# A change to a kernel

A Trainium2 kernel in raw Bass. Each change is traced through the code before it is run; then its result is given, and at the end why.

## The inputs

The reference program's inputs, by name, type and shape:

~~~text
x: float32 [128, 64, 512]
itok_B_1_198: int32 [128]
L0_cond_weights: float32 [200, 64, 64]
L0_ffn_W1: float32 [2048, 512]
L0_ffn_b1: float32 [2048]
L0_ffn_W2: float32 [512, 2048]
L0_ffn_b2: float32 [512]
~~~

## The kernel

This version passes the check below. Parts that the changes do not touch are left out, as marked.

~~~python
import concourse.bass as bass
from concourse import mybir
from concourse.alu_op_type import AluOpType as ALU
from contextlib import ExitStack
FP32 = mybir.dt.float32
FP16 = mybir.dt.float16
I32 = mybir.dt.int32
I16 = mybir.dt.int16
ACT = mybir.ActivationFunctionType
AX = mybir.AxisListType
RMAX = bass.bass_isa.ReduceOp.max
RADD = bass.bass_isa.ReduceOp.add
P = 128
def build(nc, x, cond, wcond, W1, b1, W2, b2, out):
    B, C, T = x.shape
    S = wcond.shape[0]
    H = W1.shape[0]
    ROWS = B * C
    R = 512
    NB = ROWS // R
    RT = R // P
    KT = T // P
    HT = H // P
    WCH = 4
    HC = HT // WCH
    LOADS = 8
    HL = HT // LOADS
# ... lines 28 to 39 stand in the diff
    x_v = x.rearrange("b c t -> (b c) t").rearrange("(n p) t -> p n t", p=P)
    x_cbt = x.rearrange("b c t -> c b t")
    out_v = out.rearrange("b c t -> (b c) t").rearrange("(n p) t -> p n t", p=P)
    w_rows = wcond.rearrange("s c d -> (s c) d")
    W1_v = W1.rearrange("(j p) t -> p j t", p=P)
    W2_v = W2.rearrange("(n p) h -> p n h", p=P)
    ctx = ExitStack()
    with ctx:
        def sb(name, shape, dt):
            return ctx.enter_context(nc.sbuf_tensor(name, shape, dt))
        def pb(name, shape, dt):
            return ctx.enter_context(nc.psum_tensor(name, shape, dt))
        def sem(name):
            return ctx.enter_context(nc.semaphore(name))
        NY = NB - 2
        y = sb("y", [P, NY, RT, T], FP32)
        yx = sb("yx", [P, RT, T], FP32)
        yc = sb("yc", [P, RT, T], FP32)
        wts = sb("wts", [P, 2 * KT * H + 2 * HT * R], FP16)
        T1T = wts[:, 0:KT * H].rearrange("p (k h) -> p k h", k=KT)
        T2T = wts[:, KT * H:2 * KT * H].rearrange("p (j n) -> p j n", j=HT)
# ... lines 61 to 63 left out
        b2b = sb("b2b", [P, T], FP32)
        wg = sb("wg", [P, BB, C], FP32)
        ws = sb("ws", [P, 2, BB, C], FP16)
# ... lines 67 to 77 stand in the diff
        ymax = sb("ymax", [P, NB * RT], FP32)
        ALL = slice(0, 2)
        CUT = {0: [(slice(m, m + 1), slice(n, n + 1)) for m in (0, 1) for n in (0, 1)],
# ... lines 81 to 95 left out
        csp = yc[:, :, :].bitcast(FP16).rearrange("p r t -> p (r t)")\
# ... lines 97 to 100 left out
        w1s = y[:, 4:8, :, :].rearrange("p s r t -> p (s r) t")
        w2s = y[:, 8:12, :, :].rearrange("p s r t -> p (s r t)").rearrange("p (n h) -> p n h", n=RT)
        pos1 = f16(y[:, 12:14, :, :]).rearrange("p (j t) -> p j t", j=HT)
        mask1 = hsp[:, 0, :, :]
        tern2 = f16(y[:, 0:2, :, :]).rearrange("p (n h) -> p n h", n=RT)
        neg2 = f16(y[:, 2:4, :, :]).rearrange("p (n h) -> p n h", n=RT)
        dump_v = y[:, 12, :, :].rearrange("p r t -> p (r t)")
# ... lines 108 to 114 stand in the diff
        t1_rows = T1T.rearrange("p k h -> p (k h)").bitcast(FP32).rearrange("p (m n w t) -> p w m n t", m=2, n=2, t=T)
        rest = wts[:, KT * H:].bitcast(FP32)
        parts = rest.rearrange("p (w m n t) -> p w m n t", w=3, m=4, n=2)
# ... lines 118 to 129 left out
        idt = xs[:, 0, 0:2 * B].bitcast(I32)
        slots = iter(range(128))
        def stat(n=1):
# ... lines 133 to 148 stand in the diff
        ascale, yscale = stat(), stat()
        ym, ymr, qs, qi = stat(), stat(), stat(), stat()
        magp, zero, first_gelu = stat(), stat(), stat()
        ps = pb("ps", [P, HB + 4, T], FP32)
# ... lines 153 to 181 stand in the diff
        c_made, c_copied = sem("c_made"), sem("c_copied")
        cmax_part, cmax_all = sem("cmax_part"), sem("cmax_all")
        cscale_ready, hscale_ready = sem("cscale_ready"), sem("hscale_ready")
        chi_made, c_split = sem("chi_made"), sem("c_split")
        h_summed, g_made, hhi_made, h_split = sem("h_summed"), sem("g_made"), sem("hhi_made"), sem("h_split")
        quarters_used = sem("quarters_used")
        y_moved = sem("y_moved")
        y_summed, y_stored, y_maxed = sem("y_summed"), sem("y_stored"), sem("y_maxed")
        dve_step = sem("dve_step")
        ymax_part, ymax_all, q_ready = sem("ymax_part"), sem("ymax_all"), sem("q_ready")
        xt_loaded = [sem(f"xt_loaded{b}") for b in range(NB)]
        xt_half_loaded = {b: [sem(f"xt_half_loaded{b}_{m}") for m in (0, 1)] for b in xhalf}
        eighth_used = sem("eighth_used")
        q_rounded_vector, q_rounded, o_made = sem("q_rounded_vector"), sem("q_rounded"), sem("o_made")
        o_stored = sem("o_stored")
# ... lines 197 to 219 stand in the diff
            def transfers(b, m, n):
                cut = [slice(i, i + 1) for i in range(m.start, m.stop)] if b in APART else [m]
                return [(slice(b * RT + 2 * c.start + n.start, b * RT + 2 * (c.stop - 1) + n.stop), x_piece(b, c, n), n) for c in cut]
# ... lines 223 to 256 left out
            stores = 0
            for i, (b, m, n) in enumerate(PIECES):
                sp.wait_ge(o_made, i + 1)
                for rows, source, cols in transfers(b, m, n):
                    sp.dma_start(rows_of(out_v, rows, cols), source).then_inc(o_stored, 16)
                    stores += 1
                if i == LAST_OF[b] and b < NB - XS:
                    load_tail(b + XS)
# ... lines 265 to 317 stand in the diff
                all_max_c(i + 1)
                gather(i + 2, columns)
                for h in range(2):
                    all_max(xw_part, 2 * i + 1 + h, xwr, xw, xw_all)
            block_step(0, idx[:, 2 * BB:3 * BB])
            with pool.Fori(1, NB - 2) as i:
                pool.wait_ge(x_split, 2 * i)
                block_step(i, idx[:, bass.ds((i + 2) * BB, BB)])
            all_max_c(NB - 1)
            pool.wait_ge(ymax_part, 1)
# ... lines 328 to 361 stand in the diff
                last.then_inc(h_summed, 1)
            def second(b, r, wait_bank=True):
                if wait_bank:
                    pe.wait_ge(y_stored, RT * b + r - 1)
                for j in range(HT):
                    if r == 0:
                        pe.wait_ge(h_split, HT * b + j + 1)
                    for a in range(2):
                        last = nc.tensor.matmul(psY[:, r % 2, :], hsp[:, a, j, r * P:(r + 1) * P], T2T[:, j, :],
# ... lines 371 to 381 stand in the diff
                for q, piece in enumerate(pieces):
                    for m, (part, factor) in enumerate(piece):
                        last = nc.tensor.matmul(psY[:, n % 2, q * P:(q + 1) * P], part, factor[:, :],
# ... lines 385 to 391 stand in the diff
                pe.wait_ge(t2_made, j // HC + 1)
# ... lines 393 to 429 stand in the diff
                    first(i + 1, j)
            block_step(0, True)
            with pe.Fori(1, NB - 1) as i:
                block_step(i, False)
            def last_second(r, j, last):
                for a in range(2):
                    ins = nc.tensor.matmul(psEnd[1][:, r, :], hsp[:, a, j, r * P:(r + 1) * P], T2T[:, j, :],
# ... lines 437 to 443 stand in the diff
                    ins = last_second(r, j, False)
                if j % (HT // 4) == HT // 4 - 1:
                    ins.then_inc(quarters_used, 1)
            LATE = HT - 2
            def finish(r, from_j):
                for j in range(from_j, HT):
                    if r == 0:
                        pe.wait_ge(h_split, HT * (NB - 1) + j + 1)
                    ins = last_second(r, j, j == HT - 1)
# ... lines 453 to 455 left out
            for r in (2, 3):
                for j in range(3 * HT // 4, LATE):
                    ins = last_second(r, j, False)
            ins.then_inc(eighth_used, 1)
            finish(2, LATE)
# ... lines 461 to 474 stand in the diff
                nc.scalar.activation(xs[:, js, :], xd, ACT.Copy, scale=sxw[:, 0:1])
# ... lines 476 to 482 stand in the diff
                act.wait_ge(h_summed, HT * b + j + 1)
                if wait_slot:
                    act.wait_ge(h_split, HT * b + j - HB + 1)
                nc.scalar.activation(g[:, j % HB, :], psH[:, j % HB, :], ACT.Gelu, bias=b1t[:, j:j + 1],
                                     scale=ascale).then_inc(g_made, 1)
# ... lines 488 to 496 stand in the diff
                        high_h(b, j - 1)
                    beside(j)
                high_h(b, HT - 1)
            def store1(j):
                act.wait_ge(w_turned, j + 1)
                nc.scalar.activation(T1T[:, :, j * P:(j + 1) * P],
                                     psY[:, j % 2, :].rearrange("p (k h) -> p k h", k=KT), ACT.Copy).then_inc(w_stored, 1)
            def store2(j):
                act.wait_ge(w_turned, HT + j + 1)
# ... lines 506 to 515 stand in the diff
                dump = T2T[:, c * HC:(c + 1) * HC, :]
# ... lines 517 to 552 stand in the diff
                hidden(i + 1, lambda j: high_x(2 * i + 1, 1) if j == 5 and not last else None)
            block_step(0, first_block=True)
            with act.Fori(1, NB - 2) as i:
                block_step(i)
            block_step(NB - 2, last=True)
            act.wait_ge(y_stored, RT * (NB - 1))
            nc.scalar.activation(psEnd[0], yx[:, :, :], ACT.Copy).then_inc(y_moved, 1)
# ... lines 560 to 565 left out
        def _(dve):
            steps = [0]
            def link(ins):
                steps[0] += 1
                ins.then_inc(dve_step, 1)
                dve.wait_ge(dve_step, steps[0])
# ... lines 572 to 583 stand in the diff
                nc.vector.tensor_scalar(s_c, rc, TOP, None, ALU.mult).then_inc(cscale_ready, 1)
            def scale_h(b, lk):
# ... lines 586 to 589 left out
                nc.vector.tensor_scalar(s_h, rh, TOP, None, ALU.mult)
                nc.vector.tensor_scalar(ascale, pc, 1.0 / TOP, alpha1, ALU.mult, ALU.mult).then_inc(hscale_ready, 1)
# ... lines 592 to 598 stand in the diff
                                                   in1=csp[:, 0, k, :].rearrange("p k r -> p (k r)"),
                                                   op0=ALU.mult, op1=ALU.subtract).then_inc(c_split, 1)
            def low_h(b, j):
                dve.wait_ge(hhi_made, HT * b + j + 1)
                nc.vector.scalar_tensor_tensor(out=hsp[:, 1, j, :], in0=g[:, j % HB, :], scalar=s_h,
                                               in1=hsp[:, 0, j, :], op0=ALU.mult, op1=ALU.subtract).then_inc(h_split, 1)
# ... lines 605 to 608 left out
            def max_y(b, r, tile_y, slot, wait_last=True):
                dve.wait_ge(y_stored, RT * b + r + 1)
                if wait_last:
                    dve.wait_ge(y_maxed, RT * b + r)
                nc.vector.tensor_reduce(slot, tile_y, AX.X, ALU.max, apply_absolute_value=True).then_inc(y_maxed, 1)
            def ternary2(c):
                hc = slice(c * HC * P, (c + 1) * HC * P)
# ... lines 616 to 624 stand in the diff
                    .then_inc(xw_part, 1)
            def scale_xw(n, half, lk):
# ... lines 627 to 630 left out
                nc.vector.tensor_scalar(sxw, rxw, TOP, None, ALU.mult).then_inc(xscale_ready, 1)
# ... lines 632 to 634 left out
            def low_x(n, half):
# ... lines 636 to 641 left out
                nc.vector.scalar_tensor_tensor(out=low, in0=flat(xd[C:P, :, :]), scalar=sxw[C:P, 0:1], in1=low,
                                               op0=ALU.mult, op1=ALU.subtract)
# ... lines 644 to 681 stand in the diff
                                               apply_absolute_value=True)
            dve.wait_ge(relu_summed, WCH)
            nc.vector.tensor_reduce(rs1s, rs1, AX.X, ALU.add).then_inc(sum1_part, 1)
            dve.wait_ge(n1_counted, 1)
            nc.vector.tensor_reduce(n1, psN, AX.X, ALU.add).then_inc(n_read, 1)
            dve.wait_ge(n_read, 1)
            link(nc.vector.tensor_scalar(n1c, n1, 1.0, None, ALU.max))
            link(nc.vector.reciprocal(n1c, n1c))
            dve.wait_ge(sum1_all, 1)
# ... lines 691 to 696 stand in the diff
                last = max_w2(n)
                if n >= 2:
                    low_h(0, n - 2)
            link(last)
            nc.vector.tensor_reduce(mx2, wm2, AX.X, ALU.max).then_inc(max2_part, 1)
# ... lines 702 to 709 left out
            dve.wait_ge(w_turned, HT)
            dve.wait_ge(t2_made, WCH)
# ... lines 712 to 724 stand in the diff
                store_y(i, 0, tile_y(0))
                max_y(i, 0, tile_y(0), slot(0), wait_last=not first_block)
# ... lines 727 to 757 left out
            with dve.Fori(1, NY) as i:
                done = [0]
# ... lines 760 to 816 left out
~~~

## The check

Each version is built for the chip and then run in the instruction-level simulator with its race detector on. The run must end, and the outputs must be finite and agree with the reference within bounds. A version can fail by a data race, a semaphore race, a deadlock, NaN or inf, wrong values, a read of memory that it has not written, or a refusal by the build. The simulator fills memory that was never written with NaN and refuses most reads of bytes that still belong to an earlier tile.

## Change 1, to the kernel above

~~~diff
--- before.py
+++ after.py
@@ -28,12 +28,16 @@
     THRESHOLD, QMAX, EPS = 0.05, 7.0, 1e-8
     TOP = float(2 ** 14)
     TINY = float(2.0 ** -100)
+    TINY0 = float(2.0 ** -55)
     EXPONENT = 0x7F800000
     MAGIC = 1.5 * 2 ** 23
     HB = 4
     BB = R // C
     HALF = BB // 2
-    AHEAD = 6
+    AHEAD = 3
+    EARLY = 6
+    MASKED = 2
+    COUNTS1 = {0: (0,), 1: (1, 2), 2: (3,)}
     TURNS2 = {10: (0, 1), 11: (2, 3), 12: (4, 5), 13: (6, 7), 14: (8, 9), 15: (10, 11)}
     TURNED = sum(len(t) for t in TURNS2.values())
     DIRECT = 2
@@ -67,11 +71,12 @@
         condb = sb("condb", [P, B], I32)
         idx = sb("idx", [P, B], I32)
         ids = sb("ids", [P, BB], I32)
+        idsd = sb("idsd", [P, DIRECT, RT], I32)
         ident = sb("ident", [P, P], FP16)
         ident2 = sb("ident2", [P, P], FP16)
         nident = sb("nident", [P, P], FP16)
-        idf = sb("idf", [HT, HT], FP32)
         ones = sb("ones", [P, P], FP16)
+        twos = sb("twos", [P, P], FP16)
         b1r = sb("b1r", [HT, P], FP32)
         b1t = sb("b1t", [P, HT], FP32)
         st = sb("st", [P, 128], FP32)
@@ -108,7 +113,9 @@
         xdirect = [hsp[:, 1, 0:HT // 2, :].rearrange("p j r -> p (j r)").bitcast(FP32).rearrange("p (r t) -> p r t", r=RT),
                    y[:, 4, :, :]]
         wdirect = ws[:, :, :, :].rearrange("p a b d -> p (a b d)").bitcast(FP32)\
-            .rearrange("p (r n) -> p r n", r=RT)
+            .rearrange("p (b r d) -> p b r d", b=DIRECT, d=C)
+        ones_f, ramp, idf, wide_x = (yx[:, r, 0:P] for r in range(RT))
+        wide_w, wide1, turned32 = (yx[:, r, P:2 * P] for r in range(3))
         cf = g[:, :, :]
         def place(ap):
             return ap.rearrange("p (m n t) -> p m n t", m=2, n=2)
@@ -133,16 +140,18 @@
             s = [next(slots) for _ in range(n)]
             return st[:, s[0]:s[0] + n]
         wm1, wm2 = stat(LOADS), stat(RT)
+        base, pcol, upper, pc64 = stat(), stat(), stat(), stat()
+        m1, m1r, mxw0, mxw0r, bxw0, pxw0 = stat(), stat(), stat(2), stat(2), stat(2), stat(2)
         mx1, mx1r = stat(2), stat(2)
         mx2, mx2r = stat(), stat()
         dl1, nd1, dl2, nd2 = stat(), stat(), stat(), stat()
         rs1, rs1s, rs1r = stat(WCH), stat(), stat()
         n1, n1c, sm1, alpha1, alpha1p = stat(), stat(), stat(), stat(), stat()
-        aw2, at2 = stat(RT), stat(RT)
-        sum2, sum2r = stat(2), stat(2)
+        aw2 = stat(RT)
+        sum2, sum2r = stat(), stat()
         xw, xwr, bxw, pxw, rxw, sxw = (stat(2) for _ in range(6))
         cinv = stat(2)
-        n2c, alpha2 = stat(), stat()
+        n2, n2c, alpha2 = stat(), stat(), stat()
         pm, ms, mr = stat(KT), stat(2), stat(2)
         bc, pc, rc, s_c = stat(), stat(), stat(), stat()
         bh, bh2, ph, rh, s_h = stat(), stat(), stat(), stat(), stat()
@@ -153,29 +162,38 @@
         psH = ps[:, 0:HB, :]
         psC = ps[:, HB:HB + 2, :].rearrange("p i (k r) -> p (i k) r", k=KT // 2)
         psY = ps[:, HB + 2:, :]
-        psC0 = psH[:, 0:2, :].rearrange("p i (k r) -> p (i k) r", k=KT // 2)
+        psCd = ps[:, HB:HB + 2, :].rearrange("p s (k r) -> p s k r", k=KT)
+        psCd0 = psH[:, 0:2, :].rearrange("p s (k r) -> p s k r", k=KT)
         psN = ps[:, HB, :]
+        psM = psY[:, 1, :].rearrange("p (q m) -> p q m", m=P)
+        def direct(b, s):
+            return [(xdirect[b][s * C:(s + 1) * C, 2 * h:2 * h + 2, :], x_cbt[:, bass.ds(b * BB + 4 * h + 2 * s, 2), :])
+                    for h in range(2)]
+        def rows_of_side(ap, half, s):
+            first_row = (half * HALF + 2 * s) * C
+            return ap[:, :, first_row:first_row + 2 * C]
         psEnd = [ps[:, 0:HB, :], ps[:, HB:, :]]
         cond_loaded, b1_loaded, b2_loaded = sem("cond_loaded"), sem("b1_loaded"), sem("b2_loaded")
         w1_loaded = [sem(f"w1_loaded{c}") for c in range(LOADS)]
         w2_loaded = [sem(f"w2_loaded{c}") for c in range(RT)]
         w_gathered = [sem("w_gathered0"), sem("w_gathered1")]
         pool_waited = sem("pool_waited")
-        pool_step, consts_made, ids_made = sem("pool_step"), sem("consts_made"), sem("ids_made")
+        consts_made, idx_made, ids_made = sem("consts_made"), sem("idx_made"), sem("ids_made")
         b1_turned, zero_made = sem("b1_turned"), sem("zero_made")
-        b1_ready = sem("b1_ready")
+        b1_ready, b1max_part, b1max_all = sem("b1_ready"), sem("b1max_part"), sem("b1max_all")
+        wide_made, wide_turned = sem("wide_made"), sem("wide_turned")
+        wd_gathered = [sem(f"wd_gathered{b}") for b in range(DIRECT)]
+        c0_hi_made, c0_split = sem("c0_hi_made"), sem("c0_split")
         w1abs_made = sem("w1abs_made")
         relu_summed = sem("relu_summed")
-        max1_part, max1_all = sem("max1_part"), sem("max1_all")
         max2_part, max2_all = sem("max2_part"), sem("max2_all")
         sum1_part, sum1_all = sem("sum1_part"), sem("sum1_all")
         sum2_part, sum2_all = sem("sum2_part"), sem("sum2_all")
         delta1_ready = sem("delta1_ready")
         t1_made, t2_made = sem("t1_made"), sem("t2_made")
-        diagonal_cleared = sem("diagonal_cleared")
         w_turned, w_stored = sem("w_turned"), sem("w_stored")
-        n1_counted, w2_counted = sem("n1_counted"), sem("w2_counted")
-        n_read = sem("n_read")
+        n1_counted, n2_counted = sem("n1_counted"), sem("n2_counted")
+        n_read, n2_read = sem("n_read"), sem("n2_read")
         xd_loaded, xdirect_loaded = sem("xd_loaded"), sem("xdirect_loaded")
         xw_part, xw_all, xscale_ready = sem("xw_part"), sem("xw_all"), sem("xscale_ready")
         xhi_made, x_split = sem("xhi_made"), sem("x_split")
@@ -197,23 +215,24 @@
         block = ctx.enter_context(nc.Block())
         @block.sync
         def _(sp):
-            def load_direct(b):
-                sp.dma_start(xdirect[b], x_v[:, b * RT:(b + 1) * RT, :]).then_inc(xdirect_loaded, 16)
+            def load_direct(b, sides):
+                for s in sides:
+                    for to, rows in direct(b, s):
+                        sp.dma_start(to, rows).then_inc(xdirect_loaded, 16)
             def load_half(n, first_batch):
                 for a in range(2):
                     sp.dma_start(xd[a * C:(a + 1) * C, :, :], x_cbt[:, bass.ds(first_batch, HALF), :])\
                         .then_inc(xd_loaded, 16)
-            sp.dma_start(condb[:, :], cond.rearrange("(a b) -> a b", a=1).to_broadcast([P, B])).then_inc(cond_loaded, 16)
+            load_direct(0, (0,))
             for c in range(LOADS):
                 sp.dma_start(w1s[:, c * HL:(c + 1) * HL, :], W1_v[:, c * HL:(c + 1) * HL, :]).then_inc(w1_loaded[c], 16)
-            load_direct(0)
-            sp.wait_ge(w_gathered[1], 16 * HALF)
             for n in range(RT):
                 sp.dma_start(w2s[:, n, :], W2_v[:, n, :]).then_inc(w2_loaded[n], 16)
+            sp.wait_ge(delta1_ready, 1)
             load_half(0, DIRECT * BB)
-            sp.wait_ge(t1_made, WCH)
+            sp.wait_ge(t1_made, HT // MASKED)
             sp.wait_ge(w1abs_made, LOADS)
-            load_direct(1)
+            load_direct(1, (0, 1))
             with sp.Fori(1, 2 * (NB - DIRECT)) as n:
                 sp.wait_ge(x_split, n)
                 load_half(n, n * HALF + DIRECT * BB)
@@ -265,53 +284,32 @@
             sp.wait_ge(o_stored, 16 * stores)
         @block.gpsimd
         def _(pool):
-            steps = [0]
-            def link(ins):
-                steps[0] += 1
-                ins.then_inc(pool_step, 1)
-                pool.wait_ge(pool_step, steps[0])
-            nc.gpsimd.iota(idx[0:C, :], [[0, B]], base=0, channel_multiplier=1)
-            link(nc.gpsimd.iota(idx[C:P, :], [[0, B]], base=0, channel_multiplier=1))
-            pool.wait_ge(cond_loaded, 16)
-            link(nc.gpsimd.tensor_scalar(idt, condb[:, :], 0.0, float(S), ALU.is_lt, ALU.mult))
-            link(nc.gpsimd.tensor_tensor(idt, idt, condb[:, :], ALU.add))
-            link(nc.gpsimd.tensor_scalar(idt, idt, 0.0, float(S - 1), ALU.max, ALU.min))
-            link(nc.gpsimd.tensor_scalar(idt, idt, float(C), None, ALU.mult))
-            link(nc.gpsimd.tensor_tensor(idx[:, :], idx[:, :], idt, ALU.add))
-            def gather(b, columns, direct=False):
+            def gather(b, columns):
                 nc.gpsimd.tensor_copy(ids[:, :], columns).then_inc(ids_made, 1)
-                pool.wait_ge(ids_made, b + 1)
+                pool.wait_ge(ids_made, b - DIRECT + 1)
                 pool.sem_inc(pool_waited, 1)
                 for j in range(BB):
-                    side = slice(j % 2 * C, (j % 2 + 1) * C)
                     nc.gpsimd.indirect_dma_start(
-                        out=wdirect[side, j // 2, side] if direct else wg[:, j, :], out_offset=None, in_=w_rows[:, :],
-                        in_offset=bass.IndirectOffsetOnAxis(ap=ids[0:C if direct else P, j:j + 1],
-                                                            axis=0)).then_inc(w_gathered[j // HALF], 16)
-            pool.wait_ge(diagonal_cleared, 1)
-            gather(0, idx[:, 0:BB], direct=True)
-            nc.gpsimd.memset(ident[:, :], 0.0)
-            nc.gpsimd.memset(ident2[:, :], 0.0)
-            nc.gpsimd.memset(nident[:, :], 0.0)
-            nc.gpsimd.memset(idf[:, :], 0.0)
-            link(nc.gpsimd.memset(ones[:, :], 1.0))
-            for m, n, v in ((idf, HT, 1.0), (ident, P, 1.0), (ident2, P, 2.0), (nident, P, -1.0)):
-                link(nc.gpsimd.affine_select(out=m[:, :], in_=m[:, :], compare_op=ALU.not_equal, fill=v,
-                                             base=0, pattern=[[-1, n]], channel_multiplier=1))
-            pool.sem_inc(consts_made, 1)
+                        out=wg[:, j, :], out_offset=None, in_=w_rows[:, :],
+                        in_offset=bass.IndirectOffsetOnAxis(ap=ids[:, j:j + 1], axis=0)).then_inc(w_gathered[j // HALF], 16)
+            def gather_direct(b):
+                for r in range(RT):
+                    nc.gpsimd.indirect_dma_start(
+                        out=wdirect[:, b, r, :], out_offset=None, in_=w_rows[:, :],
+                        in_offset=bass.IndirectOffsetOnAxis(ap=idsd[:, b, r:r + 1], axis=0)).then_inc(wd_gathered[b], 16)
+            pool.wait_ge(idx_made, 1)
+            gather_direct(0)
             def all_max(part, count, out_ap, in_ap, all_sem):
                 pool.wait_ge(part, count)
                 pool.sem_inc(pool_waited, 1)
                 nc.gpsimd.partition_all_reduce(out_ap, in_ap, P, RMAX).then_inc(all_sem, 1)
             def all_max_c(b):
-                all_max(cmax_part, b + 1, mr, ms, cmax_all)
-            all_max(max1_part, 1, mx1r, mx1, max1_all)
-            all_max_c(0)
+                all_max(cmax_part, b, mr, ms, cmax_all)
+            all_max(b1max_part, 1, mx1r[:, 1:2], mx1[:, 1:2], b1max_all)
+            gather_direct(1)
             pool.wait_ge(sum1_part, 1)
             nc.gpsimd.partition_all_reduce(rs1r, rs1s, P, RADD).then_inc(sum1_all, 1)
             all_max(max2_part, 1, mx2r, mx2, max2_all)
-            pool.wait_ge(c_made, 2)
-            gather(1, idx[:, BB:2 * BB], direct=True)
             pool.wait_ge(sum2_part, 1)
             nc.gpsimd.partition_all_reduce(sum2r, sum2, P, RADD).then_inc(sum2_all, 1)
             def block_step(i, columns):
@@ -328,34 +326,34 @@
             nc.gpsimd.partition_all_reduce(ymr, ym, P, RMAX).then_inc(ymax_all, 1)
         @block.tensor
         def _(pe):
-            def condition(b, half, direct=False):
-                if direct:
-                    pe.wait_ge(xdirect_loaded, 16 * b + 16)
-                    pe.wait_ge(w_gathered[half], 16 * HALF * (b + 1))
-                else:
-                    pe.wait_ge(x_split, 2 * (b - DIRECT) + half + 1)
-                if not (direct and b == 0):
-                    pe.wait_ge(c_copied, 2 * b + half)
+            def condition(b, half):
+                pe.wait_ge(x_split, 2 * (b - DIRECT) + half + 1)
+                pe.wait_ge(c_copied, 2 * (b - 1) + half)
                 for k in range(KT):
                     tk = slice(k * P, (k + 1) * P)
-                    if direct:
-                        for j in range(RT // 2):
-                            r = half * RT // 2 + j
-                            o = (psC0 if b == 0 and half == 1 else psC)[:, k, j * P:(j + 1) * P]
-                            last = nc.tensor.matmul(o, xdirect[b][:, r, tk], wdirect[:, r, :], start=True, stop=True)
-                        continue
                     for j in range(HALF):
                         n = half * HALF + j
                         for a in range(2):
                             last = nc.tensor.matmul(psC[:, k, j * C:(j + 1) * C], xs[:, n, tk], ws[:, a, n, :],
                                                     start=(a == 0), stop=(a == 1))
                 last.then_inc(c_made, 1)
-            def first(b, j, wait_bank=True):
+            def condition_direct(b, half, bank):
+                for k in range(KT):
+                    for j in range(2):
+                        for s in range(2):
+                            side = slice(s * C, (s + 1) * C)
+                            last = nc.tensor.matmul(bank[:, s, k, j * C:(j + 1) * C],
+                                                    xdirect[b][side, 2 * half + j, k * P:(k + 1) * P],
+                                                    wdirect[side, b, 2 * half + j, :], start=True, stop=True)
+                last.then_inc(c_made, 1)
+            def all_partitions(q, wide):
+                nc.tensor.transpose(psM[:, q, :], wide, idf).then_inc(wide_turned, 1)
+            def first(b, j, wait_bank=True, wait_c=True):
                 if wait_bank:
                     pe.wait_ge(g_made, HT * b + j - HB + 1)
                 for k in range(KT):
-                    if j == 0 and k % (KT // 2) == 0:
-                        pe.wait_ge(c_split, 2 * b + k // (KT // 2) + 1)
+                    if wait_c and j == 0 and k % (KT // 2) == 0:
+                        pe.wait_ge(c_split, 2 * (b - 1) + k // (KT // 2) + 1)
                     for a in range(2):
                         last = nc.tensor.matmul(psH[:, j % HB, :], T1T[:, k, j * P:(j + 1) * P], csp[:, a, k, :],
                                                 start=(k == 0 and a == 0), stop=(k == KT - 1 and a == 1))
@@ -371,11 +369,20 @@
                                                 start=(j == 0 and a == 0), stop=(j == HT - 1 and a == 1))
                 last.then_inc(y_summed, 1)
             def count1(c):
-                pe.wait_ge(t1_made, c + 1)
+                pe.wait_ge(t1_made, (c + 1) * HC // MASKED)
                 for j in range(c * HC, (c + 1) * HC):
                     last = nc.tensor.matmul(psN, ones[:, :], mask1[:, j, :], start=(j == 0), stop=(j == HT - 1))
                 if c == WCH - 1:
                     last.then_inc(n1_counted, 1)
+            def count2():
+                pe.wait_ge(t2_made, WCH)
+                for n in range(RT):
+                    for c in range(WCH):
+                        hc = slice(c * T, (c + 1) * T)
+                        nc.tensor.matmul(psN, ones[:, :], tern2[:, n, hc], start=(n == 0 and c == 0), stop=False)
+                        last = nc.tensor.matmul(psN, twos[:, :], neg2[:, n, hc], start=False,
+                                                stop=(n == RT - 1 and c == WCH - 1))
+                last.then_inc(n2_counted, 1)
             def turn(n, pieces):
                 if n >= 2:
                     pe.wait_ge(w_stored, n - 1)
@@ -385,7 +392,7 @@
                                                 start=(m == 0), stop=(m == len(piece) - 1))
                 last.then_inc(w_turned, 1)
             def turn1(j):
-                pe.wait_ge(t1_made, j // HC + 1)
+                pe.wait_ge(t1_made, j // MASKED + 1)
                 tk = [slice(k * P, (k + 1) * P) for k in range(KT)]
                 turn(j, [((pos1[:, j, t], ident2), (mask1[:, j, t], nident)) for t in tk])
             def turn2(j):
@@ -393,37 +400,50 @@
                 turn(HT + j, [((tern2[:, n, j * P:(j + 1) * P], ident),) for n in range(RT)])
             pe.wait_ge(consts_made, 1)
             pe.wait_ge(b1_loaded, 16)
-            nc.tensor.transpose(psY[:, 0, 0:HT], b1r[:, :], idf[:, :]).then_inc(b1_turned, 1)
-            condition(0, 0, direct=True)
-            condition(0, 1, direct=True)
+            nc.tensor.transpose(psY[:, 0, 0:HT], b1r[:, :], idf[0:HT, 0:HT]).then_inc(b1_turned, 1)
+            pe.wait_ge(wide_made, 1)
+            all_partitions(0, wide_x)
+            pe.wait_ge(wide_made, 2)
+            all_partitions(1, wide_w)
+            pe.wait_ge(xdirect_loaded, 64)
+            pe.wait_ge(wd_gathered[0], 16 * RT)
+            condition_direct(0, 0, psCd)
+            condition_direct(0, 1, psCd0)
+            pe.wait_ge(wide_made, 3)
+            all_partitions(2, wide1)
             pe.wait_ge(b1_ready, 1)
-            pe.wait_ge(c_copied, 1)
-            count1(0)
-            count1(1)
-            for j in range(HC):
+            for j in range(AHEAD):
                 turn1(j)
-            count1(2)
-            count1(3)
-            for j in range(HC, AHEAD):
-                turn1(j)
-            pe.wait_ge(c_copied, 2)
+            pe.wait_ge(c0_split, 4)
             for j in range(HT):
                 pe.wait_ge(w_stored, j + 1)
-                first(0, j, wait_bank=j >= HB)
+                first(0, j, wait_bank=j >= HB, wait_c=False)
+                for c in COUNTS1.get(j, ()):
+                    count1(c)
                 if AHEAD + j < HT:
                     turn1(AHEAD + j)
                 for n in TURNS2.get(j, ()):
                     turn2(n)
-            condition(1, 0, direct=True)
             for j in range(TURNED, HT):
                 turn2(j)
+            pe.wait_ge(n_read, 1)
+            count2()
             pe.wait_ge(w_stored, 2 * HT)
             def block_step(i, first_block):
                 if not first_block:
                     condition(i + 1, 0)
                 second(i, 0, wait_bank=not first_block)
-                condition(i + 1, 1, direct=first_block)
+                if first_block:
+                    pe.wait_ge(xdirect_loaded, 128)
+                    pe.wait_ge(wd_gathered[1], 16 * RT)
+                    pe.wait_ge(n2_read, 1)
+                    condition_direct(1, 0, psCd)
+                else:
+                    condition(i + 1, 1)
                 second(i, 1, wait_bank=not first_block)
+                if first_block:
+                    pe.wait_ge(c_copied, 1)
+                    condition_direct(1, 1, psCd)
                 for r in range(2, RT):
                     second(i, r)
                 for j in range(HT):
@@ -437,7 +457,7 @@
                                            start=(j == 0 and a == 0), stop=(last and a == 1))
                 return ins
             pe.wait_ge(y_stored, RT * (NB - 1))
-            pe.wait_ge(c_copied, 2 * NB)
+            pe.wait_ge(c_copied, 2 * (NB - 1))
             for j in range(3 * HT // 4):
                 pe.wait_ge(h_split, HT * (NB - 1) + j + 1)
                 for r in range(RT):
@@ -461,14 +481,24 @@
             finish(3, LATE)
         @block.scalar
         def _(act):
+            act.dma_start(condb[:, :], cond.rearrange("(a b) -> a b", a=1).to_broadcast([P, B])).then_inc(cond_loaded, 16)
+            for to, rows in direct(0, 1):
+                act.dma_start(to, rows).then_inc(xdirect_loaded, 16)
             act.dma_start(b1r[:, :], b1.rearrange("(j p) -> j p", p=P)).then_inc(b1_loaded, 16)
-            act.dma_start(b2b[:, :], b2.rearrange("(a n) -> a n", a=1).to_broadcast([P, T])).then_inc(b2_loaded, 16)
-            def copy_c(b, half, direct=False):
+            def copy_c(b, half):
                 act.wait_ge(c_made, 2 * b + half + 1)
                 rows = slice(half * HALF * C, (half + 1) * HALF * C)
-                bank = psC0 if direct and b == 0 and half == 1 else psC[:, :, :]
-                nc.scalar.activation(cf[:, :, rows], bank, ACT.Copy,
-                                     scale=1.0 if direct else cinv[:, half:half + 1]).then_inc(c_copied, 1)
+                nc.scalar.activation(cf[:, :, rows], psC[:, :, :], ACT.Copy, scale=cinv[:, half:half + 1]).then_inc(c_copied, 1)
+            def copy_c_direct(b, half):
+                act.wait_ge(c_made, 2 * b + half + 1)
+                nc.scalar.activation(rows_of_side(cf, half, 0), psCd[:, 0, :, :], ACT.Copy)
+                nc.scalar.activation(rows_of_side(cf, half, 1), psCd[:, 1, :, :], ACT.Copy).then_inc(c_copied, 1)
+            def high_c0(half, bank):
+                act.wait_ge(cscale_ready, 1)
+                act.wait_ge(c_made, half + 1)
+                for s in range(2):
+                    nc.scalar.activation(rows_of_side(csp[:, 0, :, :], half, s), bank[:, s, :, :], ACT.Copy, scale=s_c)\
+                        .then_inc(c0_hi_made, 1)
             def high_x(n, half):
                 act.wait_ge(xscale_ready, n + 1)
                 js = slice(half * HALF, (half + 1) * HALF)
@@ -476,7 +506,7 @@
                 nc.scalar.activation(ws[:, 0, js, :], wg[:, js, :], ACT.Copy, scale=sxw[:, 1:2]).then_inc(xhi_made, 1)
             def high_c(b):
                 act.wait_ge(cscale_ready, b + 1)
-                act.wait_ge(c_copied, 2 * b + 2)
+                act.wait_ge(c_copied, 2 * b)
                 for k in (slice(0, KT // 2), slice(KT // 2, KT)):
                     nc.scalar.activation(csp[:, 0, k, :], cf[:, k, :], ACT.Copy, scale=s_c).then_inc(chi_made, 1)
             def gelu(b, j, wait_slot=True):
@@ -488,9 +518,10 @@
             def high_h(b, j):
                 act.wait_ge(g_made, HT * b + j + 1)
                 nc.scalar.activation(hsp[:, 0, j, :], g[:, j % HB, :], ACT.Copy, scale=s_h).then_inc(hhi_made, 1)
-            def hidden(b, beside):
+            def hidden(b, beside, wait_c=True):
                 act.wait_ge(hscale_ready, b + 1)
-                act.wait_ge(c_split, 2 * b + 2)
+                if wait_c:
+                    act.wait_ge(c_split, 2 * b)
                 for j in range(HT):
                     gelu(b, j, wait_slot=j >= HB)
                     if j:
@@ -506,10 +537,18 @@
                 nc.scalar.activation(T2T[:, j, :], psY[:, j % 2, :], ACT.Copy).then_inc(w_stored, 1)
             act.wait_ge(zero_made, 1)
             nc.scalar.activation(first_gelu, zero, ACT.Gelu)
-            for c in range(LOADS):
+            def absolute(c):
                 act.wait_ge(w1_loaded[c], 16)
                 nc.scalar.activation(w1abs[:, c * HL:(c + 1) * HL, :], w1s[:, c * HL:(c + 1) * HL, :], ACT.Abs)\
                     .then_inc(w1abs_made, 1)
+            for c in range(5):
+                absolute(c)
+            high_c0(0, psCd)
+            absolute(5)
+            absolute(6)
+            high_c0(1, psCd0)
+            absolute(7)
+            act.dma_start(b2b[:, :], b2.rearrange("(a n) -> a n", a=1).to_broadcast([P, T])).then_inc(b2_loaded, 16)
             act.wait_ge(delta1_ready, 1)
             act.wait_ge(w1abs_made, LOADS)
             def relu1(c):
@@ -517,36 +556,31 @@
                 nc.scalar.activation(dump, w1abs[:, c * HC:(c + 1) * HC, :], ACT.Relu, bias=nd1,
                                      accum_out=rs1[:, c:c + 1]).then_inc(relu_summed, 1)
             relu1(0)
+            store1(0)
+            store1(1)
             relu1(1)
-            copy_c(0, 0, direct=True)
-            copy_c(0, 1, direct=True)
+            store1(2)
             relu1(2)
-            for j in range(HC):
+            store1(3)
+            relu1(3)
+            act.wait_ge(relu_summed, WCH)
+            for j in range(HB, EARLY):
                 store1(j)
-            high_c(0)
-            relu1(3)
-            for j in range(HC, AHEAD + 1):
-                store1(j)
-            act.wait_ge(relu_summed, WCH)
             def stores(j):
-                if AHEAD + 1 + j < HT:
-                    store1(AHEAD + 1 + j)
+                if EARLY + j < HT:
+                    store1(EARLY + j)
                 for n in TURNS2.get(j, ()):
                     store2(n)
-            hidden(0, stores)
+            hidden(0, stores, wait_c=False)
             for j in range(TURNED, HT):
                 store2(j)
             act.wait_ge(h_split, HT)
-            copy_c(1, 0, direct=True)
-            act.wait_ge(t2_made, WCH)
-            for n in range(RT):
-                nc.scalar.activation(neg2[:, n, :], tern2[:, n, :], ACT.Abs, accum_out=at2[:, n:n + 1])\
-                    .then_inc(w2_counted, 1)
+            copy_c_direct(1, 0)
             def block_step(i, first_block=False, last=False):
                 if not first_block:
                     act.wait_ge(h_split, HT * i + HT)
                     copy_c(i + 1, 0)
-                copy_c(i + 1, 1, direct=first_block)
+                copy_c_direct(1, 1) if first_block else copy_c(i + 1, 1)
                 high_c(i + 1)
                 if not last:
                     high_x(2 * i, 0)
@@ -572,12 +606,12 @@
             def bits(ap):
                 return ap.bitcast(I32)
             def max_c(b, lk):
-                dve.wait_ge(c_copied, 2 * b + 2)
+                dve.wait_ge(c_copied, 2 * b)
                 lk(nc.vector.tensor_reduce(pm, cf, AX.X, ALU.max, apply_absolute_value=True))
                 nc.vector.tensor_reduce(ms[:, 0:1], pm, AX.X, ALU.max)
                 nc.vector.tensor_reduce(ms[:, 1:2], pm, AX.X, ALU.add).then_inc(cmax_part, 1)
             def scale_c(b, lk):
-                dve.wait_ge(cmax_all, b + 1)
+                dve.wait_ge(cmax_all, b)
                 lk(nc.vector.tensor_scalar(bc, mr[:, 0:1], TINY, None, ALU.max))
                 lk(nc.vector.tensor_scalar(bits(pc), bits(bc), EXPONENT, None, ALU.bitwise_and))
                 lk(nc.vector.reciprocal(rc, pc))
@@ -592,7 +626,7 @@
             def low_c(b):
                 dve.wait_ge(cscale_ready, b + 1)
                 for h in range(2):
-                    dve.wait_ge(chi_made, 2 * b + h + 1)
+                    dve.wait_ge(chi_made, 2 * (b - 1) + h + 1)
                     k = slice(h * KT // 2, (h + 1) * KT // 2)
                     nc.vector.scalar_tensor_tensor(out=csp[:, 1, k, :].rearrange("p k r -> p (k r)"),
                                                    in0=cf[:, k, :].rearrange("p k r -> p (k r)"), scalar=s_c,
@@ -616,9 +650,14 @@
                 link(nc.vector.tensor_scalar(neg2[:, :, hc], w2s[:, :, hc], nd2, None, ALU.is_lt))
                 nc.vector.scalar_tensor_tensor(out=tern2[:, :, hc], in0=w2s[:, :, hc], scalar=dl2, in1=neg2[:, :, hc],
                                                op0=ALU.is_gt, op1=ALU.subtract).then_inc(t2_made, 1)
+            def low_c0(half, s, bank):
+                dve.wait_ge(c0_hi_made, 2 * half + s + 1)
+                nc.vector.scalar_tensor_tensor(out=rows_of_side(csp[:, 1, :, :], half, s), in0=bank[:, s, :, :], scalar=s_c,
+                                               in1=rows_of_side(csp[:, 0, :, :], half, s),
+                                               op0=ALU.mult, op1=ALU.subtract).then_inc(c0_split, 1)
             def max_xw(n, half, b):
                 dve.wait_ge(xd_loaded, 32 * n + 32)
-                dve.wait_ge(w_gathered[half], 16 * HALF * b + 16 * HALF)
+                dve.wait_ge(w_gathered[half], 16 * HALF * (b - DIRECT) + 16 * HALF)
                 js = slice(half * HALF, (half + 1) * HALF)
                 nc.vector.tensor_reduce(xw[:, 0:1], xd, AX.XY, ALU.max, apply_absolute_value=True)
                 nc.vector.tensor_reduce(xw[:, 1:2], wg[:, js, :], AX.XY, ALU.max, apply_absolute_value=True)\
@@ -644,38 +683,84 @@
                 nc.vector.scalar_tensor_tensor(out=flat(ws[:, 1, js, :]), in0=flat(wg[:, js, :]), scalar=sxw[:, 1:2],
                                                in1=flat(ws[:, 0, js, :]), op0=ALU.mult, op1=ALU.subtract)\
                     .then_inc(x_split, 1)
-            nc.vector.memset(wdirect, 0.0).then_inc(diagonal_cleared, 1)
             nc.vector.memset(magp, MAGIC)
             nc.vector.memset(zero, 0.0).then_inc(zero_made, 1)
-            for c in range(LOADS):
+            for q in range(4):
+                nc.vector.memset(base[q * 32:(q + 1) * 32, :], float(q * 32 - 1))
+            link(nc.vector.memset(ones_f, 1.0))
+            link(nc.vector.tensor_tensor_scan(turned32[:, 32:64], ones_f[:, 0:32], ones_f[:, 0:32], base, ALU.mult, ALU.add))
+            link(nc.vector.transpose(turned32[:, 0:32], turned32[:, 32:64]))
+            nc.vector.tensor_copy(pcol, turned32[:, 0:1])
+            nc.vector.tensor_tensor_scan(ramp, ones_f, ones_f, -1.0, ALU.mult, ALU.add)
+            link(nc.vector.tensor_scalar(upper, turned32[:, 0:1], float(C), float(-C), ALU.is_ge, ALU.mult))
+            link(nc.vector.tensor_tensor(pc64, upper, pcol, ALU.add))
+            dve.wait_ge(cond_loaded, 16)
+            link(nc.vector.tensor_scalar(idt, condb[:, :], 0.0, float(S), ALU.is_lt, ALU.mult))
+            link(nc.vector.tensor_tensor(idt, idt, condb[:, :], ALU.add))
+            link(nc.vector.tensor_scalar(idt, idt, 0.0, float(S - 1), ALU.max, ALU.min))
+            link(nc.vector.tensor_scalar(idx[:, :], idt, float(C), pc64, ALU.mult, ALU.add))
+            by_side = idx[:, 0:DIRECT * BB].rearrange("p (g s j) -> p s g j", s=2, j=2)
+            for s in range(2):
+                side = slice(s * C, (s + 1) * C)
+                last = nc.vector.tensor_copy(idsd[side, :, :].rearrange("p b (h j) -> p (b h) j", j=2), by_side[side, s, :, :])
+            last.then_inc(idx_made, 1)
+            nc.vector.tensor_scalar(idf, ramp, pcol, None, ALU.is_equal)
+            nc.vector.memset(ones[:, :], 1.0)
+            nc.vector.memset(twos[:, :], 2.0)
+            nc.vector.tensor_scalar(ident[:, :], ramp, pcol, None, ALU.is_equal)
+            nc.vector.tensor_scalar(ident2[:, :], ramp, pcol, 2.0, ALU.is_equal, ALU.mult)
+            nc.vector.tensor_scalar(nident[:, :], ramp, pcol, -1.0, ALU.is_equal, ALU.mult).then_inc(consts_made, 1)
+            def wide(to, column):
+                nc.vector.tensor_scalar(to, ones_f, column, None, ALU.mult).then_inc(wide_made, 1)
+            def max_w1(c):
                 dve.wait_ge(w1_loaded[c], 16)
-                last = nc.vector.tensor_reduce(wm1[:, c:c + 1], w1s[:, c * HL:(c + 1) * HL, :], AX.XY, ALU.max,
+                return nc.vector.tensor_reduce(wm1[:, c:c + 1], w1s[:, c * HL:(c + 1) * HL, :], AX.XY, ALU.max,
                                                apply_absolute_value=True)
-            link(last)
+            dve.wait_ge(xdirect_loaded, 64)
+            link(nc.vector.tensor_reduce(mxw0[:, 0:1], xdirect[0], AX.XY, ALU.max, apply_absolute_value=True))
+            wide(wide_x, mxw0[:, 0:1])
+            max_w1(0)
             dve.wait_ge(b1_turned, 1)
             nc.vector.tensor_copy(b1t[:, :], psY[:, 0, 0:HT]).then_inc(b1_ready, 1)
             dve.wait_ge(b1_ready, 1)
-            nc.vector.tensor_reduce(mx1[:, 1:2], b1t[:, :], AX.X, ALU.max, apply_absolute_value=True)
-            nc.vector.tensor_reduce(mx1[:, 0:1], wm1, AX.X, ALU.max).then_inc(max1_part, 1)
-            dve.wait_ge(max1_all, 1)
-            nc.vector.tensor_scalar(dl1, mx1r[:, 0:1], THRESHOLD, None, ALU.mult)
-            link(nc.vector.tensor_scalar(nd1, mx1r[:, 0:1], -THRESHOLD, None, ALU.mult))
+            nc.vector.tensor_reduce(mx1[:, 1:2], b1t[:, :], AX.X, ALU.max, apply_absolute_value=True).then_inc(b1max_part, 1)
+            max_w1(1)
+            dve.wait_ge(wd_gathered[0], 16 * RT)
+            link(nc.vector.tensor_reduce(mxw0[:, 1:2], wdirect[:, 0, :, :], AX.XY, ALU.max, apply_absolute_value=True))
+            wide(wide_w, mxw0[:, 1:2])
+            max_w1(2)
+            dve.wait_ge(wide_turned, 2)
+            link(nc.vector.tensor_reduce(mxw0r, psM[:, 0:2, :], AX.X, ALU.max))
+            link(nc.vector.tensor_scalar(bxw0, mxw0r, TINY0, None, ALU.max))
+            link(nc.vector.tensor_scalar(bits(pxw0), bits(bxw0), EXPONENT, None, ALU.bitwise_and))
+            link(nc.vector.tensor_scalar(pc, pxw0[:, 0:1], float(2 * C), pxw0[:, 1:2], ALU.mult, ALU.mult))
+            link(nc.vector.reciprocal(rc, pc))
+            nc.vector.tensor_scalar(s_c, rc, TOP, None, ALU.mult).then_inc(cscale_ready, 1)
+            nc.vector.tensor_scalar(mr[:, 1:2], pc, float(2 * KT), None, ALU.mult)
+            for c in range(3, LOADS):
+                last = max_w1(c)
+            link(last)
+            link(nc.vector.tensor_reduce(m1, wm1, AX.X, ALU.max))
+            wide(wide1, m1)
+            dve.wait_ge(cscale_ready, 1)
+            low_c0(0, 0, psCd)
+            dve.wait_ge(wide_turned, 3)
+            link(nc.vector.tensor_reduce(m1r, psM[:, 2, :], AX.X, ALU.max))
+            nc.vector.tensor_scalar(dl1, m1r, THRESHOLD, None, ALU.mult)
+            link(nc.vector.tensor_scalar(nd1, m1r, -THRESHOLD, None, ALU.mult))
             dve.sem_inc(delta1_ready, 1)
             def flat1(w, c):
-                return w[:, c * HC:(c + 1) * HC, :].rearrange("p j t -> p (j t)")
-            def mask_w1(c):
+                return w[:, c * MASKED:(c + 1) * MASKED, :].rearrange("p j t -> p (j t)")
+            def masks1(c):
                 nc.vector.tensor_scalar(flat1(mask1, c), flat1(w1abs, c), dl1, None, ALU.is_gt)
-            def positive_w1(c):
                 nc.vector.tensor_scalar(flat1(pos1, c), flat1(w1s, c), dl1, None, ALU.is_gt).then_inc(t1_made, 1)
             dve.wait_ge(w1abs_made, LOADS)
-            for c in range(3):
-                mask_w1(c)
-                positive_w1(c)
-            max_c(0, link)
-            mask_w1(3)
-            scale_c(0, link)
-            positive_w1(3)
-            low_c(0)
+            masks1(0)
+            low_c0(0, 1, psCd)
+            low_c0(1, 0, psCd0)
+            low_c0(1, 1, psCd0)
+            for c in range(1, HT // MASKED):
+                masks1(c)
             def max_w2(n):
                 dve.wait_ge(w2_loaded[n], 16)
                 return nc.vector.tensor_reduce(wm2[:, n:n + 1], w2s[:, n, :], AX.X, ALU.max,
@@ -691,6 +776,7 @@
             link(nc.vector.scalar_tensor_tensor(out=sm1, in0=n1, scalar=dl1, in1=rs1r, op0=ALU.mult, op1=ALU.add))
             link(nc.vector.tensor_scalar(alpha1, sm1, n1c, None, ALU.mult))
             link(nc.vector.tensor_scalar(alpha1p, alpha1, float(P), None, ALU.mult))
+            dve.wait_ge(b1max_all, 1)
             scale_h(0, link)
             MASKS2 = (3, 6, 9, 12)
             for n in range(RT):
@@ -712,13 +798,15 @@
             for n in range(RT):
                 link(nc.vector.scalar_tensor_tensor(out=dump_v, in0=w2s[:, n, :], scalar=1.0, in1=tern2[:, n, :],
                                                     op0=ALU.mult, op1=ALU.mult, accum_out=aw2[:, n:n + 1]))
-            nc.vector.tensor_reduce(sum2[:, 0:1], aw2, AX.X, ALU.add)
-            dve.wait_ge(w2_counted, RT)
-            nc.vector.tensor_reduce(sum2[:, 1:2], at2, AX.X, ALU.add).then_inc(sum2_part, 1)
+                if n == 0:
+                    dve.wait_ge(n2_counted, 1)
+                    nc.vector.tensor_reduce(n2, psN, AX.X, ALU.add).then_inc(n2_read, 1)
+            nc.vector.tensor_reduce(sum2, aw2, AX.X, ALU.add).then_inc(sum2_part, 1)
+            dve.wait_ge(n2_read, 1)
+            link(nc.vector.tensor_scalar(n2c, n2, 1.0, None, ALU.max))
+            link(nc.vector.reciprocal(n2c, n2c))
             dve.wait_ge(sum2_all, 1)
-            link(nc.vector.tensor_scalar(n2c, sum2r[:, 1:2], 1.0, None, ALU.max))
-            link(nc.vector.reciprocal(n2c, n2c))
-            link(nc.vector.tensor_scalar(alpha2, sum2r[:, 0:1], n2c, None, ALU.mult))
+            link(nc.vector.tensor_scalar(alpha2, sum2r, n2c, None, ALU.mult))
             link(nc.vector.tensor_scalar(yscale, ph, 1.0 / TOP, alpha2, ALU.mult, ALU.mult))
             dve.wait_ge(b2_loaded, 16)
             def block_step(i, tile_y, slot, lk, first_block, last_block=False):
~~~

### Trace

1. Hunks in order.
   - Constants: `AHEAD` goes from 6 to 3. `EARLY = 6`, `MASKED = 2`, `COUNTS1` and `TINY0` are new. `TURNS2` stays `{10: (0, 1), 11: (2, 3), ...}`.
   - Buffers: `idsd`, `twos`, scratch views in `yx`, and a new `wdirect` view of `ws`.
   - PSUM: `psCd` (banks 4, 5), `psCd0` (banks 0, 1), `psM` (bank 7).
   - Semaphores: `wide_made`, `wide_turned`, `c0_hi_made`, `c0_split`, `wd_gathered`, `n2_counted` and others.
   - sync: direct loads by side, w2 loads with no gather wait, later `load_half(0)`.
   - gpsimd: iota and index work leave, `gather_direct` arrives, and counts shift by one block or by `DIRECT`.
   - tensor: `condition_direct`, `all_partitions`, `count2`, and new turning and counting order.
   - scalar: `high_c0`, absolutes interleaved, stores interleaved with `relu1`.
   - vector: index and identity construction, block 0 scale from a bound, `masks1`, `low_c0`, n2 from PSUM.

2. Sizes. `pos1` is `f16(y[:, 12:14, :, :])` viewed as `(j t)` with `j=HT`. Two slots of 4·T fp32 give 16·T fp16, so HT = 16. Then HC = 4, HL = 2, and `masks1` runs 8 times. `idx[:, 2 * BB:3 * BB]` has BB = 8 and C = 64.

3. Are the new indices right? The scan from `base` gives 32q..32q+31 along the row in each quadrant. The 32×32 block transpose puts the partition number in column 0. `upper` is -64 for partitions 64 and up, so `pc64` is p mod 64 and `idx` is cond·64 + c. `by_side` takes batch 4g+2s+j, and `direct` loads batches b·8+4h+2s, two at a time. The two agree. `link` stands between each dependent pair, and `idx_made` is on the last copy.

4. Do the direct loads count correctly? Block 0 has two transfers from sync and two from scalar, which is 64. Block 1 brings the total to 128. Could a block 1 increment satisfy the wait for 64? `load_direct(1, (0, 1))` follows `sp.wait_ge(t1_made, HT // MASKED)`, meaning 8. The masks need `wide_turned` 3, which PE gives after its own wait for 64. The same wait, with `w1abs_made` at 8, also puts the overwrite of `y[:, 4]` behind every reader of `w1s`.

5. Do the new PSUM accesses collide? In `condition_direct`, side s selects both the 64-row half and the bank `bank[:, s, ...]`, so the two row tiles never share a bank. The Trainium skill's PSUM page makes two engines on one bank and quadrant an error even for two reads. `low_c0(0, 0, psCd)` reads bank 4 after `c0_hi_made` reaches 1, when scalar has moved on to bank 5. `count1` writes bank 4 only after `pe.wait_ge(c0_split, 4)`. `turn1(1)` writes bank 7 after `t1_made` 1, which follows the linked read of `psM[:, 2, :]`. None of these collides.

6. Does block 0 reach the hidden loop? Scalar does absolutes 0 to 4, then `high_c0(0, psCd)`. `cscale_ready` needs `wide_turned` 2, which PE gives before any wait on scalar. `c_made` 2 lets `high_c0(1, psCd0)` run, and `absolute(7)` brings `w1abs_made` to 8. The masks, `low_c0` and `c0_split` 4 then follow. PE issues `turn1(0)`, `turn1(1)` and `turn1(2)`; the third waits for `w_stored` 1, met by `store1(0)`. That works.

7. First trips of the PE loop. At j=0 it waits for `w_stored` 1, then runs `first`, `count1(0)` and `turn1(3)`, whose wait is `w_stored` 2. At j=1 it runs `count1(1)`, `count1(2)` and `turn1(4)`; at j=2 `count1(3)` and `turn1(5)`. So `n1_counted` rises at j=2, and `hscale_ready` can follow with `b1max_all` and `sum1_all`. Scalar has stored 0 to 5 by then. At j=3 `turn1(6)` needs `w_stored` 5, which is present.

8. A middle trip. Scalar at hidden step j runs `gelu(0, j)` and then `store1(6 + j)`, which needs `w_turned` 7+j. PE gives that at its step j+3. That PE step needs `g_made` j and `w_stored` j+4; both hold, as scalar has stored j+6 tiles before step j. The pace is sustained through j=9, where PE issues `turn1(12)`.

9. Does the second-weight turning still fit the shorter lead? The lines are `if AHEAD + j < HT: turn1(AHEAD + j)` followed by `for n in TURNS2.get(j, ()): turn2(n)`. At j=10, 3+10 = 13, so `turn1(13)` is issued. Then `TURNS2[10]` is (0, 1), so `turn2(0)` comes next. It calls `turn(HT + j, ...)`, that is n=16, and `if n >= 2: pe.wait_ge(w_stored, n - 1)` waits for `w_stored` 15.

10. How many stores can exist then? PE has finished `turn1(0)` to `turn1(13)`, so `w_turned` is 14. `store1(j)` waits for `w_turned` j+1. `store1(13)`, in scalar's step 7, raises `w_stored` to 14. `store1(14)`, in step 8, needs `w_turned` 15. `turn1(14)` stands at PE step j=11, behind the `turn2(0)` that waits. PE needs `w_stored` 15, scalar needs `w_turned` 15, and neither can move.

11. Can another increment break the circle? `w_stored` is incremented only by `store1` and `store2`. The first `store2` sits in scalar's step 10, after `store1(14)` in that queue. `w_turned` comes only from `turn`, on PE's own queue. With the earlier value 6, `turn1(15)` was issued at j=9, so all sixteen turns preceded `turn2(0)`; 3 leaves `turn1(14)` and `turn1(15)` behind it.

12. Remaining places, briefly. `all_max_c`, `scale_c`, `low_c` and `high_c` all drop one block consistently. `gather` counts from `b - DIRECT + 1`, matching `max_xw`. `count2` waits for `n_read` before reusing bank 4, but stands after the blocked loop. The homes of `w1abs` and `xd` are in left-out lines, so their overlap with the new order cannot be judged here.

13. Weighing. The traced work before PE step 10 shows no race, unwritten read or illegal operand. The circle at `turn2(0)` holds on every schedule, because it depends only on issue order and counts. The forecast is that the run stops there in a deadlock between tensor and scalar, before any output is stored.

Verdict before the run: it deadlocks (chance of passing: 3 in 100).

### Result

The version deadlocked.

~~~text
DeadlockException: Deadlock detected!
simulate(): machine quiescent with 27 timeline(s) still parked — deadlock:
  core 0 I-1865: parked on SemWait { wait: SyncWait { sync_type: semaphore, id: 143, ant_name: Some("w_turned"), wait_mode: sem_ge_imm, wait_value: Some(15), wait_reg: None }, receive_overhead_ns: 8 }
  core 0 I-209: parked on SemWait { wait: SyncWait { sync_type: semaphore, id: 138, ant_name: Some("sum2_part"), wait_mode: sem_ge_imm, wait_value: Some(1), wait_reg: None }, receive_overhead_ns: 35 }
  core 0 I-2475: parked on SemWait { wait: SyncWait { sync_type: semaphore, id: 166, ant_name: Some("hhi_made"), wait_mode: sem_ge_imm, wait_value: Some(9), wait_reg: None }, receive_overhead_ns: 7 }
[cut]
~~~

## Trying a fix

Steps 9 to 11 found this fault: I-1865, parked on `w_turned` 15, is `store1(14)`, while `turn2(0)` waits for `w_stored` 15 ahead of `turn1(14)`. The parked waits for `sum2_part` 1 and `hhi_made` 9 follow from it; the message is cut. `TURNS2` must start no earlier than `turn1(15)`, at j=12.

~~~diff
--- before.py
+++ after.py
@@ -39,5 +39,5 @@
     MASKED = 2
     COUNTS1 = {0: (0,), 1: (1, 2), 2: (3,)}
-    TURNS2 = {10: (0, 1), 11: (2, 3), 12: (4, 5), 13: (6, 7), 14: (8, 9), 15: (10, 11)}
+    TURNS2 = {12: (0, 1), 13: (2, 3), 14: (4, 5), 15: (6, 7)}
     TURNED = sum(len(t) for t in TURNS2.values())
     DIRECT = 2
~~~

At j=12 `turn1(15)` now precedes `turn2(0)` and `turn2(1)`, whose waits for `w_stored` 15 and 16 are met by scalar steps 8 and 9. At j=13 `turn2(2)` needs 17, met in scalar step 12. Tensor and scalar read the same table, and `TURNED` becomes 8, so the tail loops handle tiles 8 to 15. The remaining risk is a fault behind the loop, or an overlap in left-out lines; printed counts agree, so passing is likely. Chance of passing: 82 in 100.

The patched version passed the check.

The run confirms that block 0 passes `turn2(0)` and that the printed counts agree to the end; the patched version was not run on a chip. It cures the fault but turns 8 second-weight tiles beside the loop, not 12. "`TURNS2` must start no earlier than `turn1(15)`" holds only under the fixed `HT + j`: numbering turns and stores by issue order would serve too, but only if scalar also stored the tiles in the order in which tensor turns them. The wait `pe.wait_ge(w_stored, j + 1)`, which takes a count for first-weight tiles alone, would then have to be recounted as well.

## Why change 1 failed

The rule comes from the code: tile n may be turned only after `pe.wait_ge(w_stored, n - 1)`, and `turn2(j)` passes the fixed number `HT + j`, as if all first-weight tiles stood earlier on the queue. Before the change `AHEAD = 6` put `turn1(15)` at j = 9, ahead of `turn2(0)`. By the code's waits a chip would hang as well (not run): each queue needs a count that only the other can raise.

The trace in hindsight. The forecast was right, and steps 9 to 11 decided it; recounted, they hold.

Step 6 is false in "which PE gives before any wait on scalar": PE first passes `pe.wait_ge(b1_loaded, 16)`, raised by a DMA that the scalar queue issues. That DMA stands near the queue's head with no wait before it, so the conclusion survives.

Step 8 leaves out that `turn1(j + 6)` itself waits for `w_stored` j+5; the j+6 stores that it counts cover this.

The patched version keeps the direct loads, PSUM split and shifted counts and clears the check, so the doubts in steps 3 to 5 and 12 brought no failure there. The homes of `w1abs` and `xd` stay in left-out lines.

To carry over. When a change shortens how far one stream of tiles runs ahead of another that shares banks and a counter, recount each wait from the real issue order; a fixed offset such as `HT + j` holds only if the whole first stream is issued earlier.
